# A change to a kernel

A Trainium2 kernel in Tile for eight cores. Each change is traced through the code before it is run; then its result is given, and at the end why.

## The reference

~~~python
import numpy as np
import jax
import jax.numpy as jnp
def _softmax(x, axis=-1):
    return jax.nn.softmax(x, axis=axis)
def _gelu(x):
    return jax.nn.gelu(x, approximate=True)
def _silu(x):
    return jax.nn.silu(x)
def _sigmoid(x):
    return jax.nn.sigmoid(x)
def _layernorm(x, axis=-1, eps=1e-05):
    m = jnp.mean(x, axis=axis, keepdims=True)
    v = jnp.var(x, axis=axis, keepdims=True)
    return (x - m) / jnp.sqrt(v + eps)
def _scatter_add(tgt, idx, src, axis=0):
    return tgt.at[idx].add(src)
def _segment_sum(src, seg, n):
    return jax.ops.segment_sum(src, seg, n)
kernel_name = 'mk_xattn_ffn_d1_seqx_r8_7d802f'
def setup_float32(seed: int=0):
    np.random.seed(seed)
    _w = jnp.asarray
    def _rec_inputs():
        import jax
        import jax.numpy as jnp
        _rk = jax.random.key(0)
        x = 7.22e-05 + 1 * jax.random.normal(jax.random.fold_in(_rk, 1), (8, 56, 128), jnp.float32)
        _lenS = 56 - jax.random.randint(jax.random.fold_in(_rk, 7), (8,), 0, max(1, 56 // 4) + 1, jnp.int32)
        _lenS2 = 1500 - jax.random.randint(jax.random.fold_in(_rk, 8), (8,), 0, max(1, 1500 // 4) + 1, jnp.int32)
        _ctx_768P = jax.random.normal(jax.random.fold_in(_rk, 11), (8, 16, 96), jnp.float32)
        _ctx_768c = jax.random.dirichlet(jax.random.fold_in(_rk, 511), 0.3 * jnp.ones((16,), jnp.float32), (8, 1500))
        _ctx_768t = jnp.einsum('bsk,bkd->bsd', _ctx_768c, _ctx_768P)
        _ctx_768t = _ctx_768t * jax.lax.rsqrt(jnp.mean(jnp.square(_ctx_768t)) + 1e-12) * 0.953939
        ctx_768 = 2.09791e-05 + 1.00001 * (_ctx_768t + 0.3 * jax.random.normal(jax.random.fold_in(_rk, 611), (8, 1500, 96), jnp.float32))
        return (x, ctx_768)
    x, ctx_768 = _rec_inputs()
    def _L0_xattn_setup():
        import jax, jax.numpy as jnp
        import numpy as np
        HEADS = 8
        DIM_HEAD = 64
        SCALE = DIM_HEAD ** (-0.5)
        key = jax.random.key(0)
        ks = jax.random.split(key, 7)
        b, n, m = (4, 256, 128)
        qd, cd, inner = (128, 96, HEADS * DIM_HEAD)
        s = lambda fan_in: 1.0 / np.sqrt(fan_in)
        return {'x': jax.random.normal(ks[0], (b, n, qd), jnp.float32), 'context': jax.random.normal(ks[1], (b, m, cd), jnp.float32), 'Wq': jax.random.normal(ks[2], (qd, inner), jnp.float32) * s(qd), 'Wk': jax.random.normal(ks[3], (cd, inner), jnp.float32) * s(cd), 'Wv': jax.random.normal(ks[4], (cd, inner), jnp.float32) * s(cd), 'Wout': jax.random.normal(ks[5], (inner, qd), jnp.float32) * s(inner), 'bout': jax.random.normal(ks[6], (qd,), jnp.float32) * 0.01}
    _L0_xattn_all = _L0_xattn_setup()
    _L0_xattn_in = {k: v for k, v in _L0_xattn_all.items() if k in ('Wq', 'Wk', 'Wv', 'Wout', 'bout')}
    del _L0_xattn_all
    def _L0_ffn_setup():
        import jax, jax.numpy as jnp
        import numpy as np
        QMAX = 127.0
        def _ste_round(v):
            return v + jax.lax.stop_gradient(jnp.round(v) - v)
        def _act_fake_quant(x, clip_factor):
            scale = jax.nn.sigmoid(clip_factor) * jnp.max(jnp.abs(x)) / QMAX
            return jnp.clip(_ste_round(x / scale), -QMAX - 1.0, QMAX) * scale
        def _weight_fake_quant(w):
            scale = jnp.max(jnp.abs(w), axis=1, keepdims=True) / QMAX
            return jnp.clip(_ste_round(w / scale), -QMAX - 1.0, QMAX) * scale
        key = jax.random.key(0)
        k1, k2, k3, k4 = jax.random.split(key, 4)
        B, S, H, I = (8, 1024, 128, 352)
        return {'x': jax.random.normal(k1, (B, S, H), dtype=jnp.float32), 'clip_x': jnp.full((1,), 4.0, dtype=jnp.float32), 'clip_down': jnp.full((1,), 4.0, dtype=jnp.float32), 'w_gate': jax.random.normal(k2, (I, H), dtype=jnp.float32) * 0.02, 'w_up': jax.random.normal(k3, (I, H), dtype=jnp.float32) * 0.02, 'w_down': jax.random.normal(k4, (H, I), dtype=jnp.float32) * 0.02}
    _L0_ffn_all = _L0_ffn_setup()
    _L0_ffn_in = {k: v for k, v in _L0_ffn_all.items() if k in ('clip_x', 'clip_down', 'w_gate', 'w_up', 'w_down')}
    del _L0_ffn_all
    return {'x': x, 'ctx_768': ctx_768, 'L0_xattn_Wq': _L0_xattn_in['Wq'], 'L0_xattn_Wk': _L0_xattn_in['Wk'], 'L0_xattn_Wv': _L0_xattn_in['Wv'], 'L0_xattn_Wout': _L0_xattn_in['Wout'], 'L0_xattn_bout': _L0_xattn_in['bout'], 'L0_ffn_clip_x': _L0_ffn_in['clip_x'], 'L0_ffn_clip_down': _L0_ffn_in['clip_down'], 'L0_ffn_w_gate': _L0_ffn_in['w_gate'], 'L0_ffn_w_up': _L0_ffn_in['w_up'], 'L0_ffn_w_down': _L0_ffn_in['w_down']}
def reference_float32(x, ctx_768, L0_xattn_Wq, L0_xattn_Wk, L0_xattn_Wv, L0_xattn_Wout, L0_xattn_bout, L0_ffn_clip_x, L0_ffn_clip_down, L0_ffn_w_gate, L0_ffn_w_up, L0_ffn_w_down):
    import jax
    import jax.numpy as jnp
    def _L0_xattn_ref(x, context, Wq, Wk, Wv, Wout, bout):
        import jax, jax.numpy as jnp
        import numpy as np
        HEADS = 8
        DIM_HEAD = 64
        SCALE = DIM_HEAD ** (-0.5)
        b, n, _ = x.shape
        m = context.shape[1]
        q = (x @ Wq).reshape(b, n, HEADS, DIM_HEAD)
        k = (context @ Wk).reshape(b, m, HEADS, DIM_HEAD)
        v = (context @ Wv).reshape(b, m, HEADS, DIM_HEAD)
        sim = jnp.einsum('bihd,bjhd->bhij', q, k) * SCALE
        attn = jax.nn.softmax(sim, axis=-1)
        out = jnp.einsum('bhij,bjhd->bihd', attn, v).reshape(b, n, HEADS * DIM_HEAD)
        return out @ Wout + bout
    def _L0_ffn_ref(x, clip_x, clip_down, w_gate, w_up, w_down):
        import jax, jax.numpy as jnp
        import numpy as np
        QMAX = 127.0
        def _ste_round(v):
            return v + jax.lax.stop_gradient(jnp.round(v) - v)
        def _act_fake_quant(x, clip_factor):
            scale = jax.nn.sigmoid(clip_factor) * jnp.max(jnp.abs(x)) / QMAX
            return jnp.clip(_ste_round(x / scale), -QMAX - 1.0, QMAX) * scale
        def _weight_fake_quant(w):
            scale = jnp.max(jnp.abs(w), axis=1, keepdims=True) / QMAX
            return jnp.clip(_ste_round(w / scale), -QMAX - 1.0, QMAX) * scale
        xq = _act_fake_quant(x, clip_x[0])
        gate = jnp.einsum('bsh,ih->bsi', xq, _weight_fake_quant(w_gate))
        up = jnp.einsum('bsh,ih->bsi', xq, _weight_fake_quant(w_up))
        h = _act_fake_quant(jax.nn.silu(gate) * up, clip_down[0])
        return jnp.einsum('bsi,hi->bsh', h, _weight_fake_quant(w_down))
    x = x + _L0_xattn_ref(_layernorm(x, axis=-1), ctx_768, L0_xattn_Wq, L0_xattn_Wk, L0_xattn_Wv, L0_xattn_Wout, L0_xattn_bout)
    x = x + _L0_ffn_ref(_layernorm(x, axis=-1), L0_ffn_clip_x, L0_ffn_clip_down, L0_ffn_w_gate, L0_ffn_w_up, L0_ffn_w_down)
    return x
_drawn_inputs = setup_float32
def setup_float32(seed=0):
    import zlib
    import numpy as np
    out = dict(_drawn_inputs(seed))
    spreads = {}
    factors = {'L0_xattn_bout': 5.997,
     'L0_ffn_w_gate': 5.712,
     'L0_ffn_w_up': 5.062,
     'L0_ffn_w_down': 5.111}
    for name, (base, spread) in spreads.items():
        noise = np.random.default_rng([zlib.crc32(name.encode()), seed]).standard_normal(out[name].shape)
        drawn = base * np.exp(spread * noise) if base else spread * noise
        out[name] = jnp.asarray(drawn.astype(out[name].dtype))
    for name, factor in factors.items():
        out[name] = (out[name] * factor).astype(out[name].dtype)
    return out
def setup_inputs():
    return {k: jnp.asarray(v).astype(jnp.bfloat16) for k, v in setup_float32(0).items()}
def reference(**inputs):
    out = reference_float32(**{k: v.astype(jnp.float32) for k, v in inputs.items()})
    return jax.tree.map(lambda v: v.astype(jnp.bfloat16), out)
~~~

## The kernel

This version passes the check below.

~~~python
import struct
from concourse import bass, mybir
from concourse.libnrt import PhysicalAddress, get_dma_mask_from_physical, logical_to_physical_core_id
F32 = mybir.dt.float32
BF = mybir.dt.bfloat16
FH = mybir.dt.float16
I32 = mybir.dt.int32
ALU = mybir.AluOpType
ACT = mybir.ActivationFunctionType
AX = mybir.AxisListType
ENG = mybir.EngineType
PSUM = bass.MemoryType.PSUM
N = 56
D = 128
CD = 96
H = 8
KP = 125
NJ = 12
EPS = 1e-5
HALF = 1536.0
HK = 700
ONES2 = struct.unpack("f", struct.pack("I", 0x3F803F80))[0]
SHIFT = 24.0
ZLO = 1.0
ZHI = 60000.0
CORES = 8
def input_shard_spec():
    batch = (("core_a", "core_b", "hbm"), None, None)
    return {"x": batch, "ctx_768": batch}
def kernel(tc, ins, outs):
    nc = tc.nc
    sb_cm = tc.tile_pool(name="sb", bufs=1)
    wk_cm = tc.tile_pool(name="wk", bufs=2)
    sim_cm = tc.tile_pool(name="ps_sim", bufs=2, space=PSUM)
    acc_cm = tc.tile_pool(name="ps_acc", bufs=2, space=PSUM)
    tp_cm = tc.tile_pool(name="ps_tp", bufs=2, space=PSUM)
    with sb_cm as sb, wk_cm as wk, sim_cm as ps_sim, acc_cm as ps_acc, tp_cm as ps_tp:
        kernel(nc, tc, ins, outs[0], sb, wk, ps_sim, ps_acc, ps_tp)
def kernel(nc, tc, ins, out, sb, wk, ps_sim, ps_acc, ps_tp):
    pe, act, dve, pool = nc.tensor, nc.scalar, nc.vector, nc.gpsimd
    def T(shape, dt, name):
        return sb.tile(shape, dt, name=name, tag=name)
    def PT(shape, dt, name):
        return ps_tp.tile(shape, dt, name=name, tag="tp")
    def PS(shape, dt, name):
        return ps_sim.tile(shape, dt, name=name, tag="sp")
    def PA(shape, dt, name):
        return ps_acc.tile(shape, dt, name=name, tag="acc")
    M1 = T([128, CORES, 1], F32, "M1")
    M2 = T([128, CORES, 1], F32, "M2")
    oall = T([N, 7, D], BF, "oall")
    warm = T([128, 128], BF, "warm")
    dve.memset(warm[:].bitcast(F32), 0.0)
    dve.memset(oall[:].rearrange("n b d -> n (b d)").bitcast(F32), 0.0)
    identf = T([128, 128], F32, "identf")
    pool.memset(identf[:], 1.0)
    pool.affine_select(out=identf[:], in_=identf[:], pattern=[[-1, 128]], compare_op=ALU.is_equal,
                       fill=0.0, base=0, channel_multiplier=1)
    x_sb = T([N, D], BF, "x_sb")
    wq = T([D, 512], BF, "wq")
    wkk = T([CD, 512], BF, "wkk")
    ctx = T([KP, NJ, CD], BF, "ctx")
    wv = T([CD, 512], BF, "wv")
    wo = T([128, 4, D], BF, "wo")
    w2 = T([128, 6, D], BF, "w2")
    wd = T([D, 352], BF, "wd")
    bb = T([N, D], BF, "bb")
    clips = T([128, 2], BF, "clips")
    with tc.collective(replica_groups=[list(range(CORES))], shared_outs=[M1[:], M2[:], oall[:]], sems=3) as cc, \
            tc.manual_schedule(engines={ENG.PE, ENG.Activation, ENG.DVE, ENG.Pool, ENG.SP}):
        nc.sync.dma_start(out=x_sb[:], in_=ins["x"][0])
        ctx_src = ins["ctx_768"][0].rearrange("(p j) d -> p j d", j=NJ)
        act.dma_start(out=wkk[:], in_=ins["L0_xattn_Wk"][:, :])
        nc.sync.dma_start(out=wq[:], in_=ins["L0_xattn_Wq"][:, :])
        nc.sync.dma_start(out=ctx[:, 0:4, :], in_=ctx_src[:, 0:4, :])
        nc.sync.dma_start(out=ctx[:, 4:12, :], in_=ctx_src[:, 4:12, :])
        nc.sync.dma_start(out=wv[:], in_=ins["L0_xattn_Wv"][:, :])
        nc.sync.dma_start(out=wo[:], in_=ins["L0_xattn_Wout"].rearrange("(c p) d -> p c d", p=128))
        for k, nm in enumerate(("L0_ffn_w_gate", "L0_ffn_w_up")):
            src = ins[nm]
            nc.sync.dma_start(out=w2[:, 3 * k:3 * k + 2, :], in_=src[0:256, :].rearrange("(c p) d -> p c d", p=128))
            nc.sync.dma_start(out=w2[:, 3 * k + 2, :], in_=src[224:352, :])
        nc.sync.dma_start(out=wd[:], in_=ins["L0_ffn_w_down"][:, :])
        act.preload_act_table_set("natural_log_exp_and_others")
        epsc = T([N, 1], F32, "epsc")
        dve.memset(epsc[:], EPS)
        ident = T([128, 128], BF, "ident")
        dve.tensor_copy(ident[:], identf[:])
        identh = T([128, 128], FH, "identh")
        dve.tensor_copy(identh[:], identf[:])
        ctxT = T([CD + 1, NJ * KP], BF, "ctxT")
        dve.memset(ctxT[CD:CD + 1, 0:HK].bitcast(F32), ONES2)
        qk = T([CD + 1, 8, N], FH, "qk")
        ones112 = T([112, 1], F32, "ones112")
        ctx1 = T([KP, NJ, 98], BF, "ctx1")
        pool.memset(qk[CD:CD + 1, :, :].rearrange("p h n -> p (h n)"), -SHIFT)
        pool.memset(ones112[:], 1.0)
        pool.memset(ctx1[:, :, CD:98], 1.0)
        pool.dma_start(out=bb[:], in_=ins["L0_xattn_bout"][:].partition_broadcast(N))
        pool.dma_start(out=clips[:, 0:1], in_=ins["L0_ffn_clip_x"][:].partition_broadcast(128))
        pool.dma_start(out=clips[:, 1:2], in_=ins["L0_ffn_clip_down"][:].partition_broadcast(128))
        wps = PA([128, 128], F32, "wps")
        def heat(n):
            for k in range(n):
                pe.matmul(wps[:], lhsT=warm[:], rhs=warm[:], start=True, stop=True)
        heat(23)
        st = T([N, 6], F32, "st")
        dve.bn_stats(out=st[:], in_=x_sb[:])
        mv = T([N, 2], F32, "mv")
        dve.bn_aggr(out=mv[:], in_=st[:])
        dve.memset(ctxT[CD:CD + 1, HK:].bitcast(F32), ONES2)
        lv = T([N, 1], F32, "lv")
        act.activation(out=lv[:], in_=mv[:, 1:2], func=ACT.Ln, bias=epsc[:])
        rs = T([N, 1], F32, "rs")
        act.activation(out=rs[:], in_=lv[:], func=ACT.Exp, scale=-0.5)
        xn = T([N, D], FH, "xn")
        dve.tensor_scalar(out=xn[:], in0=x_sb[:], scalar1=mv[:, 0:1], scalar2=rs[:], op0=ALU.subtract, op1=ALU.mult)
        pwk = PT([128, 4, CD], BF, "pwk")
        for c in range(4):
            pe.transpose(pwk[:, c, :], wkk[:, 128 * c:128 * c + 128], ident[0:CD, 0:CD])
        wkT = T([128, 4, CD], BF, "wkT")
        act.copy(wkT[:], pwk[:])
        heat(5)
        def ctx_group(g, pool_of):
            pc = pool_of([CD, 4, 128], BF, "pc%d" % g)
            for k in range(4):
                pe.transpose(pc[:, k, 0:KP], ctx[:, 4 * g + k, :], ident[0:KP, 0:KP])
            return pc
        def ctx_out(copy, g, pc):
            copy(ctxT[0:CD, 500 * g:500 * g + 500].rearrange("p (j n) -> p j n", j=4), pc[:, :, 0:KP])
        pxn = PT([D, N], FH, "pxn")
        pe.transpose(pxn[:], xn[:], identh[0:N, 0:N])
        xnT = T([D, N], FH, "xnT")
        dve.tensor_copy(xnT[:], pxn[:])
        pc0 = ctx_group(0, PS)
        pool.tensor_copy(ctx1[:, 0:4, 0:CD], ctx[:, 0:4, :])
        pool.tensor_copy(ctx1[:, 4:12, 0:CD], ctx[:, 4:12, :])
        qT = T([128, 4, N], FH, "qT")
        pq = [PT([128, 2, N], F32, "pq%d" % k) for k in range(2)]
        for c in range(4):
            pe.matmul(pq[c // 2][:, c % 2, :], lhsT=wq[:, 128 * c:128 * c + 128], rhs=xnT[:], start=True, stop=True)
        for s in range(2):
            rows = slice(64 * s, 64 * s + 64)
            dve.tensor_copy(qT[rows, 0:2], pq[0][rows])
            act.copy(qT[rows, 2:4], pq[1][rows])
        ctx_out(act.copy, 0, pc0)
        def fold_k(s, pool_of):
            pqk = [pool_of([CD, 2, N], F32, "pqk%d" % k) for k in range(2)]
            for c in range(4):
                pe.matmul(pqk[c // 2][:, c % 2, :], lhsT=wkT[64 * s:64 * s + 64, c, :], rhs=qT[64 * s:64 * s + 64, c, :],
                          start=True, stop=True)
            dve.tensor_copy(qk[0:CD, 4 * s:4 * s + 2, :], pqk[0][:])
            dve.tensor_copy(qk[0:CD, 4 * s + 2:4 * s + 4, :], pqk[1][:])
        fold_k(0, PA)
        pc1 = ctx_group(1, PS)
        pwv = PT([128, 4, CD], BF, "pwv")
        for c in range(4):
            pe.transpose(pwv[:, c, :], wv[:, 128 * c:128 * c + 128], ident[0:CD, 0:CD])
        wvT = T([128, 4, CD], BF, "wvT")
        dve.tensor_copy(wvT[:], pwv[:])
        pc2 = ctx_group(2, PT)
        ctx_out(act.copy, 1, pc1)
        ctx_out(dve.tensor_copy, 2, pc2)
        def sims(hf, g):
            sp = PS([KP, 2, 512], F32, "sp")
            for k in range(4):
                j = 4 * g + k
                pe.matmul(sp[:, k // 2, 224 * (k % 2):224 * (k % 2) + 224], lhsT=ctxT[:, KP * j:KP * j + KP],
                          rhs=qk[:, 4 * hf:4 * hf + 4, :].rearrange("p c n -> p (c n)"), start=True, stop=True)
            pr = wk.tile([KP, 2, 448], FH, name="pr", tag="pr", bufs=3)
            if (hf, g) in ((0, 0), (1, 2)):
                for b in range(2):
                    act.activation(out=pr[:, b, :], in_=sp[:, b, 0:448], func=ACT.Exp, scale=0.125)
            else:
                act.activation(out=pr[:], in_=sp[:, :, 0:448], func=ACT.Exp, scale=0.125)
            return pr
        def pv(acc, pr, g):
            for k in range(4):
                j = 4 * g + k
                for c in range(2):
                    lo = 224 * (k % 2) + 112 * c
                    pe.matmul(acc[:, c, :], lhsT=pr[:, k // 2, lo:lo + 112], rhs=ctx1[:, j, 0:97],
                              start=(j == 0 and c == 0), stop=(j == NJ - 1), skip_group_check=True)
        on = T([112, 4, CD], FH, "on")
        ot = T([CD, 4, 112], FH, "ot")
        rz = T([112, 4], F32, "rz")
        zc = T([112, 4], F32, "zc")
        bad = T([112, 4], F32, "bad")
        def scale_rows(acc, hf):
            sl = slice(2 * hf, 2 * hf + 2)
            dve.reciprocal(rz[:, sl], acc[:, :, CD])
            dve.tensor_tensor(out=on[:, sl, :], in0=acc[:, :, 0:CD],
                              in1=rz[:, sl].unsqueeze(2).to_broadcast([112, 2, CD]), op=ALU.mult)
        def check_rows(acc, hf):
            sl = slice(2 * hf, 2 * hf + 2)
            dve.tensor_scalar(out=zc[:, sl], in0=acc[:, :, CD], scalar1=ZHI, scalar2=None, op0=ALU.min)
            dve.scalar_tensor_tensor(out=bad[:, sl], in0=zc[:, sl], scalar=ZLO, in1=acc[:, :, CD],
                                     op0=ALU.max, op1=ALU.not_equal)
        def flip(hf):
            pot = PT([CD, 2, 112], FH, "pot")
            for c in range(2):
                pe.transpose(pot[:, c, :], on[:, 2 * hf + c, :], identh[0:112, 0:112])
            return pot
        def flip_out(hf, pot):
            dve.tensor_copy(ot[:, 2 * hf:2 * hf + 2, :], pot[:])
        wvo = T([CD, 8, D + 2], FH, "wvo")
        wom = T([128, 4, 2], FH, "wom")
        pool.memset(wom[:].rearrange("p c s -> p (c s)"), 0.0)
        def mean_o():
            src, n = wo, D
            while n > 1:
                n //= 2
                t = T([128, 4, n], F32, "wos%d" % n)
                pool.tensor_tensor(out=t[:], in0=src[:, :, 0:n], in1=src[:, :, n:2 * n], op=ALU.add)
                src = t
            for s in range(2):
                rows = slice(64 * s, 64 * s + 64)
                pool.tensor_scalar(out=wom[rows, :, s], in0=src[rows, :, 0], scalar1=-1.0 / D, scalar2=None, op0=ALU.mult)
        def fold_o(s):
            pw = PT([CD, 4, D], F32, "pw")
            for c in range(4):
                pe.matmul(pw[:, c, :], lhsT=wvT[64 * s:64 * s + 64, c, :], rhs=wo[64 * s:64 * s + 64, c, :],
                          start=True, stop=True)
            return pw
        def keep_o(s, pw):
            dve.tensor_copy(wvo[:, 4 * s:4 * s + 4, 0:D], pw[:])
        def fold_mean():
            pm = PA([CD, 4, 2], F32, "pom")
            for c in range(4):
                pe.matmul(pm[:, c, :], lhsT=wvT[:, c, :], rhs=wom[:, c, :], start=True, stop=True)
            return pm
        def keep_mean(pm):
            dve.tensor_copy(wvo[:, :, D].rearrange("p (s c) -> p c s", s=2), pm[:])
        def project(py, hf):
            for h in range(4 * hf, 4 * hf + 4):
                c, s = divmod(h, 2)
                pe.matmul(py[:], lhsT=ot[:, c, N * s:N * s + N], rhs=wvo[:, h, 0:D + 1], start=(h == 0), stop=(h == H - 1))
        xb = T([N, D], F32, "xb")
        xbs = T([N, 1], F32, "xbs")
        xbm = T([N, 1], F32, "xbm")
        x1 = T([N, D], F32, "x1")
        nm = T([N, 1], F32, "nm")
        xc = T([N, D], F32, "xc")
        sq = T([N, D], F32, "sq")
        ss = T([N, 1], F32, "ss")
        lv2 = T([N, 1], F32, "lv2")
        rs2 = T([N, 1], F32, "rs2")
        rm0 = T([N, 1], F32, "rm0")
        rm1 = T([N, 1], F32, "rm1")
        def residual_ln(py):
            dve.tensor_tensor(out=nm[:], in0=py[:, D:D + 1], in1=xbm[:], op=ALU.add)
            dve.tensor_tensor(out=x1[:], in0=py[:, 0:D], in1=xb[:], op=ALU.add)
            act.activation(out=sq[:], in_=x1[:], func=ACT.Square, bias=nm[:], accum_out=ss[:])
            dve.tensor_scalar(out=xc[:], in0=x1[:], scalar1=nm[:], scalar2=None, op0=ALU.add)
            act.activation(out=lv2[:], in_=ss[:], func=ACT.Ln, bias=epsc[:], scale=1.0 / D)
            act.activation(out=rs2[:], in_=lv2[:], func=ACT.Exp, scale=-0.5)
            dve.tensor_reduce(out=rm0[:], in_=xc[:], axis=AX.X, op=ALU.max, apply_absolute_value=True)
        def rowmax():
            dve.tensor_tensor(out=rm1[:], in0=rm0[:], in1=rs2[:], op=ALU.mult)
        amax = T([128, 6], F32, "amax")
        wsc = T([128, 6], F32, "wsc")
        winv = T([128, 6], F32, "winv")
        w2q = T([128, 6, D], FH, "w2q")
        w2T = T([D, 6, 128], FH, "w2T")
        chalf = T([128, N], FH, "chalf")
        pool.memset(chalf[:], -HALF)
        nhalf = T([128, 1], F32, "nhalf")
        pool.memset(nhalf[:], -HALF)
        def gu_max():
            dve.tensor_reduce(out=amax[:], in_=w2[:], axis=AX.X, op=ALU.max, apply_absolute_value=True)
        def gu_scale():
            dve.tensor_scalar(out=wsc[:], in0=amax[:], scalar1=1.0 / 127.0, scalar2=None, op0=ALU.mult)
            dve.reciprocal(winv[:], wsc[:])
        def gu_quant(c):
            pool.tensor_scalar(out=w2q[:, c, :], in0=w2[:, c, :], scalar1=winv[:, c:c + 1], scalar2=HALF,
                              op0=ALU.mult, op1=ALU.add)
        dmax = T([D, 1], F32, "dmax")
        dsc = T([D, 1], F32, "dsc")
        dinv = T([D, 1], F32, "dinv")
        dt_ = T([D, 352], FH, "dt_")
        wdq = T([D, 352], FH, "wdq")
        wdT = T([128, 3, D], FH, "wdT")
        ce = T([128, 2], F32, "ce")
        ce1 = T([128, 2], F32, "ce1")
        sg = T([128, 2], F32, "sg")
        idsc = T([128, 2, 128], F32, "idsc")
        def d_max():
            dve.tensor_reduce(out=dmax[:], in_=wd[:], axis=AX.X, op=ALU.max, apply_absolute_value=True)
        def d_scale():
            dve.tensor_scalar(out=dsc[:], in0=dmax[:], scalar1=1.0 / 127.0, scalar2=None, op0=ALU.mult)
            dve.reciprocal(dinv[:], dsc[:])
        def d_quant():
            pool.tensor_scalar(out=dt_[:], in0=wd[:], scalar1=dinv[:], scalar2=HALF, op0=ALU.mult, op1=ALU.add)
            pool.tensor_scalar(out=wdq[:], in0=dt_[:], scalar1=HALF, scalar2=dsc[:], op0=ALU.subtract, op1=ALU.mult)
        pool.tensor_tensor(out=xb[:], in0=x_sb[:], in1=bb[:], op=ALU.add)
        mean_o()
        acc0 = PA([112, 2, 97], F32, "acc0")
        p0 = sims(0, 0)
        p1 = sims(0, 1)
        fold_k(1, PT)
        pw = fold_o(0)
        keep_o(0, pw)
        gu_max()
        p2 = sims(0, 2)
        act.activation(out=ce[:], in_=clips[:], func=ACT.Exp, scale=-1.0)
        pool.tensor_scalar(out=ce1[:], in0=ce[:], scalar1=1.0, scalar2=127.0, op0=ALU.add, op1=ALU.mult)
        pv(acc0, p0, 0)
        p3 = sims(1, 0)
        pv(acc0, p1, 1)
        p4 = sims(1, 1)
        pm = fold_mean()
        gu_scale()
        d_max()
        keep_mean(pm)
        for c in range(6):
            gu_quant(c)
        pv(acc0, p2, 2)
        dve.tensor_reduce(out=xbs[:], in_=xb[:], axis=AX.X, op=ALU.add)
        scale_rows(acc0, 0)
        d_scale()
        check_rows(acc0, 0)
        dve.tensor_scalar(out=xbm[:], in0=xbs[:], scalar1=-1.0 / D, scalar2=None, op0=ALU.mult)
        dve.reciprocal(sg[:], ce1[:])
        d_quant()
        for k in range(2):
            pool.tensor_scalar(out=idsc[:, k, :], in0=identf[:], scalar1=sg[:, k:k + 1], scalar2=None, op0=ALU.mult)
        p5 = sims(1, 2)
        acc1 = PA([112, 2, 97], F32, "acc1")
        pv(acc1, p3, 0)
        pv(acc1, p4, 1)
        pw = fold_o(1)
        keep_o(1, pw)
        pot = flip(0)
        flip_out(0, pot)
        py = PA([N, D + 1], F32, "py")
        pv(acc1, p5, 2)
        project(py, 0)
        pw2 = PS([D, 8, 128], FH, "pw2")
        for c in range(6):
            pe.transpose(pw2[:, c, :], w2q[:, c, :], identh[:])
        act.activation(out=w2T[:], in_=pw2[:, 0:6, :], func=ACT.Identity, bias=nhalf[:])
        scale_rows(acc1, 1)
        pot = flip(1)
        check_rows(acc1, 1)
        flip_out(1, pot)
        pbad = PT([1, 4], F32, "pbad")
        pe.matmul(pbad[:], lhsT=ones112[:], rhs=bad[:], start=True, stop=True)
        project(py, 1)
        flag = T([1, 1], I32, "flag")
        dve.tensor_reduce(out=flag[:], in_=pbad[:], axis=AX.X, op=ALU.max)
        unsafe = nc.values_load(flag[0:1, 0:1], engines=[ENG.PE, ENG.Activation, ENG.DVE])
        residual_ln(py)
        rowmax()
        with tc.If(unsafe > 0, preferred_fallthrough_block=False):
            mx2 = T([112, 4, 2], F32, "mx2")
            mx = T([112, 4], F32, "mx")
            mrow = T([112, 4, CD + 1], FH, "mrow")
            dve.memset(mrow[:], 0.0)
            for c in range(4):
                ma = PS([112, 2, 512], F32, "ma")
                for k in range(2):
                    pe.matmul(ma[:, k, 0:500], lhsT=qk[0:CD, 2 * c:2 * c + 2, :].rearrange("p h n -> p (h n)"),
                              rhs=ctxT[0:CD, 500 * k:500 * k + 500], start=True, stop=True)
                dve.tensor_reduce(out=mx2[:, c, 0:1], in_=ma[:, :, 0:500], axis=AX.XY, op=ALU.max)
                mb = PS([112, 512], F32, "mb")
                pe.matmul(mb[:, 0:500], lhsT=qk[0:CD, 2 * c:2 * c + 2, :].rearrange("p h n -> p (h n)"),
                          rhs=ctxT[0:CD, 1000:1500], start=True, stop=True)
                dve.tensor_reduce(out=mx2[:, c, 1:2], in_=mb[:, 0:500], axis=AX.X, op=ALU.max)
            dve.tensor_reduce(out=mx[:], in_=mx2[:], axis=AX.X, op=ALU.max)
            dve.tensor_scalar(out=mrow[:, :, CD], in0=mx[:], scalar1=-1.0, scalar2=None, op0=ALU.mult)
            pmr = PT([CD + 1, 4, 112], FH, "pmr")
            for c in range(4):
                pe.transpose(pmr[:, c, :], mrow[:, c, :], identh[0:112, 0:112])
            dve.tensor_copy(qk[CD:CD + 1, :, :].rearrange("p h n -> p (h n)"),
                            pmr[CD:CD + 1, :, :].rearrange("p c n -> p (c n)"))
            pyb = None
            for hf in range(2):
                accb = PA([112, 2, 97], F32, "accb%d" % hf)
                for g in range(3):
                    pv(accb, sims(hf, g), g)
                scale_rows(accb, hf)
                flip_out(hf, flip(hf))
            pyb = PA([N, D + 1], F32, "pyb")
            project(pyb, 0)
            project(pyb, 1)
            residual_ln(pyb)
            rowmax()
        def broadcast_max(rm, P, name, M, k):
            prm = PT([128, P], F32, name + "p")
            pe.matmul(prm[:], lhsT=rm[:].to_broadcast([P, 128]), rhs=idsc[0:P, k, 0:P], start=True, stop=True)
            mine = T([128, 1], F32, name)
            dve.tensor_reduce(out=mine[:], in_=prm[:], axis=AX.X, op=ALU.max)
            return cc.remote_dma_broadcast_einops(M[:], mine[:], remote_sem=cc.sems[k], repeat="R p c -> S p R c")
        def chip_scale(name, M, k, inc):
            cc.wait_inc(cc.sems[k], inc, acquire=[M[:]])
            sx = T([128, 1], F32, name + "sx")
            dve.tensor_reduce(out=sx[:], in_=M[:], axis=AX.XY, op=ALU.max)
            inv = T([128, 1], F32, name + "inv")
            dve.reciprocal(inv[:], sx[:])
            return sx, inv
        def quant(dst, src, inv, shape, name):
            t = T(shape, F32, name + "t")
            dve.tensor_scalar(out=t[:], in0=src, scalar1=inv[:], scalar2=127.0, op0=ALU.mult, op1=ALU.min)
            dve.tensor_scalar(out=dst, in0=t[:], scalar1=-128.0, scalar2=HALF, op0=ALU.max, op1=ALU.add)
        inc1 = broadcast_max(rm1, N, "m1", M1, 0)
        x2 = T([N, D], F32, "x2")
        dve.tensor_scalar(out=x2[:], in0=xc[:], scalar1=rs2[:], scalar2=None, op0=ALU.mult)
        px2 = PT([D, N], F32, "px2")
        pe.transpose(px2[:], x2[:], identf[0:N, 0:N])
        act.preload_act_table_set("silu_and_others")
        pwd = PT([128, 3, D], FH, "pwd")
        for c, lo in enumerate((0, 128, 224)):
            pe.transpose(pwd[:, c, :], wdq[:, lo:lo + 128], identh[:])
        act.copy(wdT[:], pwd[:])
        pool.memset(wdT[0:32, 2, :], 0.0)
        pgu = [PS([128, 3, N], F32, "pg"), PS([128, 3, N], F32, "pu")]
        for k in range(2):
            for c in range(3):
                pe.matmul(pgu[k][:, c, :], lhsT=w2T[:, 3 * k + c, :], rhs=chalf[:], start=(c == 0), stop=False,
                          skip_group_check=True)
        sx, inv1 = chip_scale("a", M1, 0, inc1)
        xq = T([D, N], FH, "xq")
        quant(xq[:], px2[:], inv1, [D, N], "qa")
        sgu = T([128, 6], F32, "sgu")
        dve.tensor_scalar(out=sgu[:], in0=wsc[:], scalar1=sx[:], scalar2=None, op0=ALU.mult)
        for k in range(2):
            for c in range(3):
                pe.matmul(pgu[k][:, c, :], lhsT=w2T[:, 3 * k + c, :], rhs=xq[:], start=False, stop=(c == 2),
                          skip_group_check=True)
        sl = T([128, 3, N], F32, "sl")
        hh = T([128, 3, N], F32, "hh")
        for c in range(3):
            act.activation(out=sl[:, c, :], in_=pgu[0][:, c, :], func=ACT.Silu, scale=sgu[:, c:c + 1])
            dve.scalar_tensor_tensor(out=hh[:, c, :], in0=pgu[1][:, c, :], scalar=sgu[:, 3 + c:4 + c],
                                     in1=sl[:, c, :], op0=ALU.mult, op1=ALU.mult)
        po = PT([N, D], F32, "po")
        for c in range(3):
            pe.matmul(po[:], lhsT=chalf[:], rhs=wdT[:, c, :], start=(c == 0), stop=False, skip_group_check=True)
        rmh = T([128, 1], F32, "rmh")
        dve.tensor_reduce(out=rmh[:], in_=hh[:], axis=AX.XY, op=ALU.max, apply_absolute_value=True)
        inc2 = broadcast_max(rmh, 128, "m2", M2, 1)
        sh, inv2 = chip_scale("b", M2, 1, inc2)
        hq = T([128, 3, N], FH, "hq")
        quant(hq[:], hh[:], inv2, [128, 3, N], "qb")
        for c in range(3):
            pe.matmul(po[:], lhsT=hq[:, c, :], rhs=wdT[:, c, :], start=False, stop=(c == 2), skip_group_check=True)
        fin = T([N, D], BF, "fin")
        dve.scalar_tensor_tensor(out=fin[:], in0=po[:], scalar=sh[0:N, :], in1=x1[:], op0=ALU.mult, op1=ALU.add)
        for arm in tc.SwitchCoreId([ENG.Pool], n=512):
            rank = arm.logical % CORES
            base = arm.logical - rank
            def phys(r):
                return logical_to_physical_core_id((base + r) % 128, arm.node_id_4 & 1, trn_type="TRN2")
            root = phys(0)
            if rank == 0:
                total = sum(bin(get_dma_mask_from_physical(phys(r), root)).count("1") for r in range(1, CORES))
                cc.wait_inc(cc.sems[2], total, acquire=[oall[:]])
            else:
                cc.remote_dma(oall[:, rank - 1, :], fin[:], remote_sem=cc.sems[2],
                              pid=PhysicalAddress.from_phys(root).pnc, routing_id=arm.pa.rid,
                              dma_engine_mask=get_dma_mask_from_physical(arm.pa.phys, root))
    nc.sync.dma_start(out=out[0], in_=fin[:])
    nc.sync.dma_start(out=out[1:8].rearrange("b n d -> n b d"), in_=oall[:])
~~~

## The check

Each version is built for the chip and then run in the instruction-level simulator with its race detector on. The run must end, and the outputs must be finite and agree with the reference within bounds. A version can fail by a data race, a semaphore race, a deadlock, NaN or inf, wrong values, a read of memory that it has not written, or a refusal by the build. The simulator fills memory that was never written with NaN and refuses most reads of bytes that still belong to an earlier tile. Tile gives a tile its slot at its first write; tiles of one tag take their slots in the order in which the code first writes them, while other ready work may be reordered; a deadlock over slots is found when the kernel is built.

## Change 1, to the kernel above

~~~diff
--- before.py
+++ after.py
@@ -48,10 +48,11 @@
         return ps_acc.tile(shape, dt, name=name, tag="acc")
     M1 = T([128, CORES, 1], F32, "M1")
     M2 = T([128, CORES, 1], F32, "M2")
-    oall = T([N, 7, D], BF, "oall")
+    oall = nc.dram_tensor("oall", [7, N, D], BF)
+    zer = T([N, D], BF, "zer")
     warm = T([128, 128], BF, "warm")
     dve.memset(warm[:].bitcast(F32), 0.0)
-    dve.memset(oall[:].rearrange("n b d -> n (b d)").bitcast(F32), 0.0)
+    dve.memset(zer[:], 0.0)
     identf = T([128, 128], F32, "identf")
     pool.memset(identf[:], 1.0)
     pool.affine_select(out=identf[:], in_=identf[:], pattern=[[-1, 128]], compare_op=ALU.is_equal,
@@ -66,7 +67,7 @@
     wd = T([D, 352], BF, "wd")
     bb = T([N, D], BF, "bb")
     clips = T([128, 2], BF, "clips")
-    with tc.collective(replica_groups=[list(range(CORES))], shared_outs=[M1[:], M2[:], oall[:]], sems=3) as cc, \
+    with tc.collective(replica_groups=[list(range(CORES))], shared_outs=[M1[:], M2[:], oall[:, :, :]], sems=3) as cc, \
             tc.manual_schedule(engines={ENG.PE, ENG.Activation, ENG.DVE, ENG.Pool, ENG.SP}):
         nc.sync.dma_start(out=x_sb[:], in_=ins["x"][0])
         ctx_src = ins["ctx_768"][0].rearrange("(p j) d -> p j d", j=NJ)
@@ -454,10 +455,10 @@
             root = phys(0)
             if rank == 0:
                 total = sum(bin(get_dma_mask_from_physical(phys(r), root)).count("1") for r in range(1, CORES))
-                cc.wait_inc(cc.sems[2], total, acquire=[oall[:]])
+                cc.wait_inc(cc.sems[2], total, acquire=[oall[:, :, :]])
             else:
-                cc.remote_dma(oall[:, rank - 1, :], fin[:], remote_sem=cc.sems[2],
+                cc.remote_dma(oall[rank - 1], fin[:], remote_sem=cc.sems[2],
                               pid=PhysicalAddress.from_phys(root).pnc, routing_id=arm.pa.rid,
                               dma_engine_mask=get_dma_mask_from_physical(arm.pa.phys, root))
     nc.sync.dma_start(out=out[0], in_=fin[:])
-    nc.sync.dma_start(out=out[1:8].rearrange("b n d -> n b d"), in_=oall[:])
+    nc.sync.dma_start(out=out[1:8], in_=oall[:, :, :])
~~~

### Trace

1. The diff, in order.
   - Hunk 1a: `oall` changes from an SBUF tile `[56, 7, 128]` BF, tag "oall", to `nc.dram_tensor("oall", [7, N, D], BF)`.
   - Hunk 1b: a new SBUF tile `zer`, `[56, 128]` BF, with its own tag.
   - Hunk 1c: the `dve.memset` over `oall` goes, and `dve.memset(zer[:], 0.0)` comes in its place.
   - Hunk 2: `shared_outs` names `oall[:, :, :]` in place of `oall[:]`.
   - Hunk 3a: the rank 0 acquire names `oall[:, :, :]`.
   - Hunk 3b: the remote DMA writes `oall[rank - 1]` in place of `oall[:, rank - 1, :]`.
   - Hunk 3c: the closing DMA is `out[1:8]` from `oall[:, :, :]`, with no rearrange on the destination.
   - No PSUM bank, PSUM tag or semaphore number is touched; `sems=3` stays.

2. Space. SBUF loses 7*128*2 = 1792 bytes per partition and gains 256 for `zer`. The DRAM tensor is 7*56*128*2 = 100352 bytes. Nothing grows on chip, so the space question closes here.

3. Shapes of the remote writes. `fin` is `[56, 128]` BF; `oall[rank - 1]` is `[56, 128]` BF. Rank 1 writes `oall[0]`, rank 4 writes `oall[3]`, rank 7 writes `oall[6]`. Each block is 14336 bytes, at offsets 0, 43008 and 86016, and the last ends at 100352. The seven blocks are disjoint and in bounds. No cast takes place.

4. Shape of the closing copy. `out[1:8]` is `[7, 56, 128]` and `oall[:, :, :]` is `[7, 56, 128]`. Block r-1 lands in `out[r]`, as before, since the old form moved `oall[:, r-1, :]` to `out[r]`. The order of batches on rank 0 is right. How many engines carry it costs time, not correctness.

5. Does the semaphore count change on rank 0? `total` sums the mask bits over r = 1..7 of `get_dma_mask_from_physical(phys(r), root)`, and each sender passes the mask for its own address and the same root. Both sides use the same function, and neither line is edited. The destination is now HBM; whether the builder increments differently for it is not in the printed lines. `cc.sems[2]` still has one waiter, rank 0's Pool arm, and only the seven senders name it. No semaphore race shows.

6. Does the final read on rank 0 run ahead of the wait? `cc.wait_inc(cc.sems[2], total, acquire=[oall[:, :, :]])` names the whole tensor, and the closing DMA reads the same whole tensor after the collective block. The acquire is the access that the read is to be ordered after. Tracking of a raw DRAM tensor by Tile is not shown in the lines; `out` is a DRAM operand of the same kind of DMA. The printed lines give no unordered pair.

7. Can a sender's data be overwritten by an initialising write? The old memset stood before the collective opened, and `shared_outs` named its bytes. In the new code no local write to `oall` exists, so nothing can overwrite a remote block. That closes the overwrite question and opens the next one.

8. Who writes `oall` before the closing DMA reads it, core by core? The writers under that name are: `cc.remote_dma(oall[rank - 1], ...)`, and nothing else. Its `pid` comes from `PhysicalAddress.from_phys(root).pnc`, where `root = phys(0)`. So all seven writes land in the `oall` of rank 0.
   - Rank 0: blocks 0 to 6 are all written, by ranks 1 to 7.
   - Rank 1: it sends `oall[0]` to the root; its own `oall` gets 0 of 100352 bytes.
   - Rank 7: it sends `oall[6]` to the root; its own `oall` also gets 0 bytes.

9. Does `zer` fill that gap? `zer` appears twice: `zer = T([N, D], BF, "zer")` and `dve.memset(zer[:], 0.0)`. No DMA reads it and no hunk sends it to `oall`. The zeros stay in SBUF. Hunk headers 48,10→48,11, then 66→67 and 454→455 show a shift of one line throughout, so no added copy is hidden between the hunks.

10. Is the closing read guarded by rank? `nc.sync.dma_start(out=out[1:8], in_=oall[:, :, :])` stands outside `for arm in tc.SwitchCoreId(...)`, at the outer level of the function, so every core runs it. On ranks 1 to 7 it copies seven blocks of unwritten DRAM into `out[1:8]`. Before the change the memset made those blocks zero on every core, which is what kept these copies finite.

11. What does the simulator give for those bytes? By the check's text, memory never written is filled with NaN. The copy is BF to BF without arithmetic, so NaN passes unchanged into `out[1:8]` on seven cores. The bytes belong to no earlier tile, so the refusal for another tile's data is not the mechanism; NaN in an output is.

12. Could only rank 0's output count? Ranks 1 to 7 previously returned zeros in `out[1:8]`, which do not equal the reference, so the comparison of values can hardly cover them. Finiteness, however, is asked of outputs and of the run, and the NaN is moved by an instruction of each of these cores. Whether DRAM scratch is filled like SBUF is not stated separately; the sentence says "memory".

13. Remaining places. The memset of `zer` is a plain bf16 write to SBUF, legal on VectorE, and `zer` has no reader to race with. `fin` is written by `dve.scalar_tensor_tensor` before both of its readers, unchanged. `M1` and `M2` keep their form.

14. Weighing. A refusal of a DRAM operand by the remote DMA is conceivable but rests on no printed line. The unwritten `oall` on ranks 1 to 7 is certain on every schedule: the only initialising write was removed and its replacement goes to a tile nobody reads. The forecast is that NaN reaches `out[1:8]` on the non-root cores; the escape would be a check that looks at rank 0 alone.

Verdict before the run: it produces NaN or inf (chance of passing: 22 in 100).

### Result

The version produced NaN or inf.

~~~text
concourse.bass_interp.WorkerFailure: Worker process crashed during simulation: 2 (exit code 1), 3 (exit code 1), 4 (exit code 1), 5 (exit code 1), 7 (exit code 1), 8 (exit code 1)
Worker 2 raised bass_rust.NonfiniteError: oall has 50176 nan elements, 100%
(The other workers' errors are in this exception's `raised`, and on stderr.)
~~~

## Trying a fix

Steps 8 to 11 found this fault: NonfiniteError names `oall`, and 50176 = 7 * 56 * 128 elements, 100%, is the whole tensor on a core that receives nothing. A repair must put `zer` into all seven blocks on every core before the collective opens.

~~~diff
--- before.py
+++ after.py
@@ -54,4 +54,6 @@
     dve.memset(warm[:].bitcast(F32), 0.0)
     dve.memset(zer[:], 0.0)
+    for r in range(CORES - 1):
+        nc.sync.dma_start(out=oall[r], in_=zer[:])
     identf = T([128, 128], F32, "identf")
     pool.memset(identf[:], 1.0)
~~~

Seven copies of [56, 128] BF fill all 50176 elements on each core, so the closing DMA reads zeros where no peer writes. They stand before the collective, whose `shared_outs` names the whole tensor, so on rank 0 the remote blocks should come later. The risk is that a raw DRAM tensor is ordered less strictly than a tile, which would show as a race on `oall`, or that a count for an HBM destination differs from `total`. Space is unchanged. Chance of passing: 77 in 100.

The patched version passed the check.

The run confirms that `oall` filled from `zer` closes the fault, with no race reported on `oall` and `total` unedited; the patched version was not run on a chip. It cures the fault and keeps the DRAM buffer. The try's "must put `zer` into all seven blocks on every core" is too strong: on rank 0 the peers fill all seven. It costs seven local copies per core, and the closing copy still moves zeros on ranks 1 to 7.

## Why change 1 failed

The rule is the check's, confirmed by the message: unwritten memory holds NaN, and a BF read of it by a DMA such as the closing copy stops the worker. In the first kernel the same closing read was protected by the `dve.memset` over `oall`, which ran on every core. On a chip (not run) ranks 1 to 7 would copy leftover bytes into their own `out[1:8]`, where the first kernel's zeros passed the check, while rank 0's gather would be complete, so rank 0's result would not suffer.

The trace in hindsight. Step 8 decided it, by listing the writers core by core; steps 9 and 10 closed the ways out, the unread `zer` and the unguarded copy.

Step 5 is false in "one waiter, rank 0's Pool arm": `cc.wait_inc` executes nothing by default, and what waits is the later access to `oall`, here the closing DMA on `nc.sync`.

The numbers 1792, 256, 100352, 14336, 43008 and 86016 recount correctly.

The result settles step 12's doubts: a DRAM tensor is filled with NaN too, and reads on ranks other than 0 are checked. The message names `oall`, so the worker likely stopped at the source, before the copy that step 11 follows into `out[1:8]`. Step 5's doubt about increments for a DRAM destination, and step 6's about the tracking of a raw DRAM tensor, are eased by the patched version, which keeps the send, the count and the closing read and passes.

To carry over. When a gather buffer is replaced and its clearing write is dropped or redirected, list the writers of the new buffer on each core, and check that on every core which runs the later read, all the bytes it reads are written first, by peers or by the core itself.
